# A change to a kernel

A Trainium2 kernel in raw Bass. Each change is traced through the code before it is run; then its result is given, and at the end why.

## The reference

~~~python
import numpy as np
import jax
import jax.numpy as jnp
def _softmax(x, axis=-1):
    return jax.nn.softmax(x, axis=axis)
def _gelu(x):
    return jax.nn.gelu(x, approximate=True)
def _silu(x):
    return jax.nn.silu(x)
def _sigmoid(x):
    return jax.nn.sigmoid(x)
def _layernorm(x, axis=-1, eps=1e-05):
    m = jnp.mean(x, axis=axis, keepdims=True)
    v = jnp.var(x, axis=axis, keepdims=True)
    return (x - m) / jnp.sqrt(v + eps)
def _scatter_add(tgt, idx, src, axis=0):
    return tgt.at[idx].add(src)
def _segment_sum(src, seg, n):
    return jax.ops.segment_sum(src, seg, n)
kernel_name = 'mk_seq_preln_d1_jaxref_r8_572a75'
def setup_inputs(seed: int=0):
    np.random.seed(seed)
    _w = jnp.asarray
    def _L0_attn_setup():
        import jax, jax.numpy as jnp
        import numpy as np
        D_MODEL = 128
        H = 8
        S = 128
        HD = 128
        LV = 12
        B = 2
        T = 256
        def _level_structure(t, num_levels):
            idx = np.arange(t)
            d = idx[:, None] - idx[None, :]
            lvl = np.where(d <= 0, 0, np.floor(np.log2(np.maximum(d, 1))).astype(np.int64) + 1)
            lvl = np.minimum(lvl, num_levels - 1)
            mask = d >= 0
            return (jnp.asarray(lvl), jnp.asarray(mask))
        key = jax.random.key(seed)
        ks = jax.random.split(key, 8)
        sd = 1.0 / np.sqrt(D_MODEL)
        return {'x': jax.random.normal(ks[0], (B, T, D_MODEL), jnp.float32), 'Wq': jax.random.normal(ks[1], (H * S, D_MODEL), jnp.float32) * sd, 'Wk': jax.random.normal(ks[2], (H * S, D_MODEL), jnp.float32) * sd, 'Wv': jax.random.normal(ks[3], (H * HD, D_MODEL), jnp.float32) * sd, 'Wg': jax.random.normal(ks[4], (H, D_MODEL), jnp.float32) * sd, 'bg': jnp.zeros((H,), jnp.float32), 'Wdl': jax.random.normal(ks[5], (H * LV, D_MODEL), jnp.float32) * sd, 'Lparam': jnp.ones((H, LV), jnp.float32), 'Wo': jax.random.normal(ks[6], (D_MODEL, H * HD), jnp.float32) / np.sqrt(H * HD), 'ln_g': jnp.ones((D_MODEL,), jnp.float32), 'ln_b': jnp.zeros((D_MODEL,), jnp.float32)}
    _L0_attn_in = _L0_attn_setup()
    def _L0_ffn_setup():
        import jax, jax.numpy as jnp
        import numpy as np
        IN_DIM = 128
        OUT_DIM = 128
        NUM_EXPERTS = 8
        TOP_K = 2
        key = jax.random.key(seed)
        ks = jax.random.split(key, 5)
        s = 1.0 / np.sqrt(IN_DIM)
        x = jax.random.normal(ks[0], (4, 256, IN_DIM), dtype=jnp.float32)
        Wg = jax.random.uniform(ks[1], (IN_DIM, NUM_EXPERTS), jnp.float32, -s, s)
        bg = jnp.zeros((NUM_EXPERTS,), jnp.float32)
        We = jax.random.uniform(ks[2], (NUM_EXPERTS, OUT_DIM, IN_DIM), jnp.float32, -s, s)
        be = jax.random.uniform(ks[3], (NUM_EXPERTS, OUT_DIM), jnp.float32, -s, s)
        return {'x': x, 'Wg': Wg, 'bg': bg, 'We': We, 'be': be}
    _L0_ffn_in = _L0_ffn_setup()
    _d = {'L0_attn_x': _L0_attn_in['x'], 'L0_attn_Wq': _L0_attn_in['Wq'], 'L0_attn_Wk': _L0_attn_in['Wk'], 'L0_attn_Wv': _L0_attn_in['Wv'], 'L0_attn_Wg': _L0_attn_in['Wg'], 'L0_attn_bg': _L0_attn_in['bg'], 'L0_attn_Wdl': _L0_attn_in['Wdl'], 'L0_attn_Lparam': _L0_attn_in['Lparam'], 'L0_attn_Wo': _L0_attn_in['Wo'], 'L0_attn_ln_g': _L0_attn_in['ln_g'], 'L0_attn_ln_b': _L0_attn_in['ln_b'], 'L0_ffn_Wg': _L0_ffn_in['Wg'], 'L0_ffn_bg': _L0_ffn_in['bg'], 'L0_ffn_We': _L0_ffn_in['We'], 'L0_ffn_be': _L0_ffn_in['be']}
    _x0 = _d['L0_attn_x']
    _d['L0_attn_x'] = jax.random.normal(jax.random.fold_in(jax.random.key(seed), 1), (8, 1024, 128), dtype=_x0.dtype)
    del _x0
    return _d
def reference(L0_attn_x, L0_attn_Wq, L0_attn_Wk, L0_attn_Wv, L0_attn_Wg, L0_attn_bg, L0_attn_Wdl, L0_attn_Lparam, L0_attn_Wo, L0_attn_ln_g, L0_attn_ln_b, L0_ffn_Wg, L0_ffn_bg, L0_ffn_We, L0_ffn_be):
    def _L0_attn_ref(x, Wq, Wk, Wv, Wg, bg, Wdl, Lparam, Wo, ln_g, ln_b):
        import jax, jax.numpy as jnp
        import numpy as np
        D_MODEL = 128
        H = 8
        S = 128
        HD = 128
        LV = 12
        B = 2
        T = 256
        def _level_structure(t, num_levels):
            idx = np.arange(t)
            d = idx[:, None] - idx[None, :]
            lvl = np.where(d <= 0, 0, np.floor(np.log2(np.maximum(d, 1))).astype(np.int64) + 1)
            lvl = np.minimum(lvl, num_levels - 1)
            mask = d >= 0
            return (jnp.asarray(lvl), jnp.asarray(mask))
        b, t, _ = x.shape
        q = (x @ Wq.T).reshape(b, t, H, S)
        k = (x @ Wk.T).reshape(b, t, H, S)
        v = (x @ Wv.T).reshape(b, t, H, HD)
        g = -jax.nn.softplus(x @ Wg.T + bg)
        dl = (x @ Wdl.T).reshape(b, t, H, LV)
        lam = jax.nn.softplus(dl + Lparam[None, None])
        G = jnp.cumsum(g, axis=1)
        lvl, mask = _level_structure(t, LV)
        scale = 1.0 / np.sqrt(S)
        scores = jnp.einsum('bthd,bshd->bhts', q, k) * scale
        Gh = G.transpose(0, 2, 1)
        logdecay = Gh[:, :, :, None] - Gh[:, :, None, :]
        logdecay = jnp.where(mask[None, None], logdecay, -jnp.inf)
        decay = jnp.exp(logdecay)
        lvl_oh = jax.nn.one_hot(lvl, LV, dtype=x.dtype)
        lamw = jnp.einsum('bthl,tsl->bhts', lam, lvl_oh)
        A = scores * decay * lamw
        y = jnp.einsum('bhts,bshd->bthd', A, v).reshape(b, t, H * HD)
        out = y @ Wo.T + x
        mu = out.mean(-1, keepdims=True)
        var = out.var(-1, keepdims=True)
        return (out - mu) * jax.lax.rsqrt(var + 1e-05) * ln_g + ln_b
    def _L0_ffn_ref(x, Wg, bg, We, be):
        import jax, jax.numpy as jnp
        import numpy as np
        IN_DIM = 128
        OUT_DIM = 128
        NUM_EXPERTS = 8
        TOP_K = 2
        gate = jax.nn.softmax(x @ Wg + bg, axis=-1)
        topk_vals, topk_idx = jax.lax.top_k(gate, TOP_K)
        onehot = jax.nn.one_hot(topk_idx, NUM_EXPERTS, dtype=gate.dtype)
        gate_sparse = jnp.einsum('bsk,bske->bse', topk_vals, onehot)
        gate_sparse = gate_sparse / jnp.sum(gate_sparse, axis=-1, keepdims=True)
        y = jnp.einsum('bsi,eoi->bseo', x, We) + be[None, None, :, :].transpose(0, 1, 2, 3)
        out = jnp.einsum('bseo,bse->bso', y, gate_sparse)
        return out
    x = L0_attn_x
    x = x + _L0_attn_ref(_layernorm(x, axis=-1), L0_attn_Wq, L0_attn_Wk, L0_attn_Wv, L0_attn_Wg, L0_attn_bg, L0_attn_Wdl, L0_attn_Lparam, L0_attn_Wo, L0_attn_ln_g, L0_attn_ln_b)
    x = x + _L0_ffn_ref(_layernorm(x, axis=-1), L0_ffn_Wg, L0_ffn_bg, L0_ffn_We, L0_ffn_be)
    return x
_drawn_inputs = setup_inputs
def setup_inputs(seed=0):
    import zlib
    import numpy as np
    out = dict(_drawn_inputs(seed))
    spreads = {'L0_attn_bg': (0.0, 0.345),
     'L0_attn_Lparam': (1.0, 0.2),
     'L0_attn_ln_g': (1.0, 0.2),
     'L0_attn_ln_b': (0.0, 0.1),
     'L0_ffn_bg': (0.0, 0.1)}
    factors = {'L0_ffn_be': 2.931}
    for name, (base, spread) in spreads.items():
        noise = np.random.default_rng([zlib.crc32(name.encode()), seed]).standard_normal(out[name].shape)
        drawn = base * np.exp(spread * noise) if base else spread * noise
        out[name] = jnp.asarray(drawn.astype(out[name].dtype))
    for name, factor in factors.items():
        out[name] = (out[name] * factor).astype(out[name].dtype)
    return out
~~~

## The kernel

This version passes the check below. Parts that the changes do not touch are left out, as marked.

~~~python
from contextlib import ExitStack
import numpy as np
import concourse.bass as bass
from concourse import mybir
P = 128
B, T, D = 8, 1024, 128
H = 8
LV = 12
E = 8
NC = T // P
NH = B * H
NLV = 11
LOW = 8
HIGH = NLV - LOW
TA = P // (2 * LOW)
NTA = P // TA
TB = 16
NTB = P // TB
KB = 2 * HIGH * TB
HF = P // 2
NLOG = LV * H + H
SCALE = 1.0 / np.sqrt(np.float32(P))
EPS = 1e-5
FLOOR = -60000.0
F32 = mybir.dt.float32
F32R = mybir.dt.float32r
F16 = mybir.dt.float16
BF16 = mybir.dt.bfloat16
# ... lines 29 to 35 stand in the diff
for _j in range(NC):
    for _lo in (0, T // 2):
        _a = max(_j * P, _lo)
        if _a < _lo + T // 2:
            GROUPS.append((_j, _a, _lo + T // 2))
NG = len(GROUPS)
UNITS = [[(0, 0, 8)], [(1, 1, 7)], [(2, 2, 6)], [(4, 4, 4), (5, 5, 3)], [(3, 3, 5)]]
NU = len(UNITS)
# ... lines 44 to 55 stand in the diff
    out = np.zeros((P, NCONST), np.float32)
    row = np.arange(P)
    s = np.arange(P)[None, None, :]
    def put(name, a):
        lo, hi = CONST[name]
        a = a.reshape(a.shape[0], -1)
        out[:a.shape[0], lo:hi] = a
    l_a, q_a = (row // 2 % LOW)[:, None, None], (row // (2 * LOW))[:, None, None]
    t_a = np.arange(NTA)[None, :, None] * TA + q_a
    put("ma0", (s <= t_a) & (level(t_a - s) == l_a))
    put("ma1", (s > t_a) & (level(P + t_a - s) == l_a))
    rb = np.arange(KB)
    l_b, q_b = (rb // 2 % HIGH + LOW)[:, None, None], (rb // (2 * HIGH))[:, None, None]
    t_b = np.arange(NTB)[None, :, None] * TB + q_b
    for d in (1, 2, 4):
# ... lines 71 to 77 stand in the diff
    out[:, CONST["first"][0]:CONST["first"][1]] = E - np.arange(E)
    return out
def program(nc, x, Wq, Wk, Wv, Wg, bg, Wdl, Lparam, Wo, ln_g, ln_b, fWg, fbg, fWe, fbe, masks, table, out):
    m_dram = nc.dram_tensor("m_scratch", [H, P, 2, P], F32, kind="Internal").ap()
    n_dram = nc.dram_tensor("n_scratch", [H // 2, P, 2, 2, P], F32, kind="Internal").ap()
    ea_dram = nc.dram_tensor("ea_scratch", [B, H * LOW, 2, T], F16, kind="Internal").ap()
    eb_dram = nc.dram_tensor("eb_scratch", [B, H * HIGH, 2, T], F16, kind="Internal").ap()
    with ExitStack() as outer:
        def sb(name, shape, dt=F32):
# ... lines 87 to 94 stand in the diff
        wet_lo = sb("wet_lo", [P, E * P], F32R)
        fwg2 = sb("fwg2", [P, 2 * E], F32R)
        wcat_hi = sb("wcat_hi", [P, NLOG], F32R)
        wcat_lo = sb("wcat_lo", [P, NLOG], F32R)
        def c(name, rows_=P):
            return cst[0:rows_, CONST[name][0] - NMASK:CONST[name][1] - NMASK]
# ... lines 101 to 107 stand in the diff
NA = LAG + 1
Q_U, NV = 2, 4
FULL = [g for g, (_j, _a, _b) in enumerate(GROUPS) if _b - _a == P]
# ... lines 111 to 114 left out
HC = NC // 2
# ... lines 116 to 120 left out
CHAIN_TILE = 6
U_AT = {0: 0, 3: 1, 5: 2, 7: 3, 10: 4}
Q_AT = {7: 0, 20: 1}
# ... lines 124 to 129 stand in the diff
           220: [('EL', 0)], 230: [('H', 2)], 233: [('H', 3)], 234: [('EL', 1)], 244: [('H', 4)], 257: [('H', 5)],
           264: [('H', 6)], 278: [('H', 7)], 286: [('H', 8)], 301: [('H', 9)], 316: [('H', 10)],
# ... lines 132 to 152 left out
LAST_TAKER = {"Y": (ACT_MORE, "y"), "T": (DVE_MORE, "t_low"), "Z": (DVE_MORE, "z"), "G": (DVE_MORE, "sums"),
              "EL": (DVE_MORE, "l_low"), "X": (DVE_MORE, "x_low"), "L": (DVE_MORE, "gate"), "H": (DVE_MORE, "up")}
def slot_pieces(n, place):
    b, h = divmod(n, H)
    base = 4 * NG * n
    out = []
    if place in Q_AT and 0 < n < NH - 1:
        out.append((("q", n + 1, Q_AT[place]), base + [k for k in Q_OUT if Q_OUT[k] == Q_AT[place]][0]))
    if n % 2 and place in V_AT and n + 1 < NH:
        out.append((("v", (n + 1) // 2, V_AT[place]), base + [k for k in V_LOW if V_LOW[k] == V_AT[place]][0]))
    for kind, i in PE_MORE.get(4 * NG * h + place, ()):
        table, name = LAST_TAKER[kind]
        at = 4 * NG * H * b + [k for k in table if (name, i) in table[k]][0]
        if kind in TOKEN_PIECES and b + 1 < B:
            out.append(((kind, b + 1, i), at))
        if kind not in TOKEN_PIECES and b:
            out.append(((kind, b - 1, i), at))
# ... lines 170 to 179 left out
_order += [p for _n in range(NH) for _g in range(4 * NG) for p in slot_pieces(_n, _g)]
_order += [(p, 4 * NH * NG + _i) for _i, p in enumerate(LAST_PIECES)]
for _p, _at in _order:
    _k = 0 if _until[0] < _until[1] else 1
    AUX_AT[_p] = (len(AUX_AT), _k, _count[_k])
# ... lines 185 to 191 stand in the diff
            return ctx.enter_context(nc.sbuf_tensor(name, shape, dt))
        def pb(name, shape):
            return ctx.enter_context(nc.psum_tensor(name, shape, F32))
        def sem(name):
            return ctx.enter_context(nc.semaphore(name))
# ... lines 197 to 200 left out
        ra = [sb(f"ra{k}", [P, NTA, TA, NC], F16) for k in range(2)]
# ... lines 202 to 233 left out
        gl = [sb(f"gl{k}", [P, NC, E]) for k in range(8)]
        gm = [sb(f"gm{k}", [P, NC]) for k in range(6)]
        yt = late[:, 0, :]
        def first_use(at, n, rows_=P):
            return w_all[0:rows_, at:at + n]
# ... lines 239 to 245 stand in the diff
        be_t, wsum, shift_e = (first_use(W1 + 2 * WD + i * E, E) for i in range(3))
        be8 = first_use(W1 + 2 * WD + 4 * E, P, E)
        we_v = we.rearrange("p (e c) -> p e c", e=E)
        wcr = first_use(W1 + 4 * WD, P, NLOG)
        row1 = first_use(W1 + 4 * WD + P, NLOG + 2 * P + E, 1)
# ... lines 251 to 263 left out
        mask_in, n_in = sem("mask_in"), sem("n_in")
        s_qk, s_vo, s_we, s_cst, s_ones = (sem(n) for n in ("s_qk", "s_vo", "s_we", "s_cst", "s_ones"))
        s_lw, s_row, s_exp = sem("s_lw"), sem("s_row"), sem("s_exp")
        s_consts, s_m, s_wot, s_wotc, s_n, s_wet = (sem(n) for n in ("s_consts", "s_m", "s_wot", "s_wotc", "s_n", "s_wet"))
# ... lines 268 to 274 stand in the diff
        aux_full, aux_free = sem("aux_full"), [sem(f"aux_free{k}") for k in range(2)]
        t = {k: sem(f"t_{k}") for k in ("x_in st mv ve rs sh xn0 xn1 hi abs exp ln lam g lamc sums run bias lnl ell el_hi "
                                        "el_lo stored").split()}
        e = {k: sem(f"e_{k}") for k in ("x_in xb st1 mv1 ve1 rs1 r0 r1 x1 st2 mv2 ve2 rs2 ms2 sh2 x20 x21 hi gate gexp gates "
                                        "chain total last h_full h_act h_chain side").split()}
        out_done = [sem(f"out_done{f}") for f in range(2)]
        RA_IN, RB_IN, EL = TA * 16, TB * 16, 4 * 16
        lng = rows[:, NLOG:NLOG + P]
        lnb = rows[:, NLOG + P:NLOG + 2 * P]
        fb = rows[:, NLOG + 2 * P:NLOG + 2 * P + E]
# ... lines 285 to 298 left out
        def tiles_of(part):
            return slice(0, NC) if part is None else halves[part]
        def upto(b, part):
            return 2 * b + (2 if part is None else part + 1)
        def parts(part):
            return 2 if part is None else 1
        def over(row, n, tiles):
            return row[:, None, :].broadcast_to([P, tiles, n])
# ... lines 307 to 312 left out
        def store_el_part(eng, b, part):
            src = (elt_hi, elt_lo)[part]
            eng.dma_start(ea_dram[b, :, part], src[0:NA_ROWS, :]).then_inc(t["stored"], 16)
            eng.dma_start(eb_dram[b, :, part], src[NA_ROWS:NE_ROWS, :]).then_inc(t["stored"], 16)
# ... lines 317 to 331 left out
        def mean_var(dve, b, part, stats, mv, ve, s_st, s_mv, s_ve):
            tiles = tiles_of(part)
            base = b * MEAN_VAR + (MEAN_VAR if part else 0)
            even, odd = stats[:, tiles, 1], stats[:, tiles, 4]
            dve.wait_ge(s_st, NC * b + tiles.stop)
            dve.tensor_tensor(mv[:, 1, tiles], even, odd, ALU.add).then_inc(s_mv, 1)
            dve.tensor_tensor(mv[:, 2, tiles], even, odd, ALU.subtract).then_inc(s_mv, 1)
            dve.tensor_tensor(mv[:, 3, tiles], stats[:, tiles, 2], stats[:, tiles, 5], ALU.add).then_inc(s_mv, 1)
            dve.wait_ge(s_mv, base + 3)
            dve.tensor_scalar(mv[:, 0, tiles], mv[:, 1, tiles], -0.5, None, ALU.mult).then_inc(s_mv, 1)
            dve.scalar_tensor_tensor(mv[:, 4, tiles], mv[:, 2, tiles], 0.25, mv[:, 2, tiles], ALU.mult,
                                     ALU.mult).then_inc(s_mv, 1)
            dve.tensor_scalar(mv[:, 5, tiles], mv[:, 3, tiles], 1.0 / D, EPS, ALU.mult, ALU.add).then_inc(s_mv, 1)
            dve.wait_ge(s_mv, base + MEAN_VAR)
            dve.tensor_tensor(ve[:, tiles], mv[:, 4, tiles], mv[:, 5, tiles], ALU.add).then_inc(s_ve, parts(part))
        def pool_mean_var(pool, b, stats, mv, ve, s_st, s_mv, s_ve):
            base = b * MEAN_VAR
# ... lines 349 to 351 left out
            pool.wait_ge(s_mv, base + 2)
            pool.tensor_scalar(mv[:, 0, :], mv[:, 1, :], -0.5, None, ALU.mult).then_inc(s_mv, 1)
            pool.tensor_scalar(mv[:, 5, :], mv[:, 3, :], 1.0 / D, EPS, ALU.mult, ALU.add).then_inc(s_mv, 1)
            pool.wait_ge(s_mv, base + 4)
            pool.tensor_tensor(mv[:, 2, :], stats[:, :, 1], mv[:, 0, :], ALU.add).then_inc(s_mv, 1)
            pool.wait_ge(s_mv, base + 5)
            pool.tensor_tensor(mv[:, 4, :], mv[:, 2, :], mv[:, 2, :], ALU.mult).then_inc(s_mv, 1)
            pool.wait_ge(s_mv, base + MEAN_VAR)
            pool.tensor_tensor(ve[:, :], mv[:, 4, :], mv[:, 5, :], ALU.add).then_inc(s_ve, 2)
        def apply(eng, b, i0, dst, src, rs, sh, s_sh, s_dst):
            eng.wait_ge(s_sh, 2 * b + i0 // HC + 1)
            for i in range(i0, i0 + 2):
                eng.tensor_scalar(dst[:, i, :], src[:, i, :], rs[:, i:i + 1], sh[:, i:i + 1],
                                  ALU.mult, ALU.add).then_inc(s_dst, 1)
# ... lines 366 to 369 left out
        with nc.Block() as block:
            @block.sync
            def _(sp):
# ... lines 373 to 382 left out
                def load_levels(n):
                    if n >= 2:
                        sp.wait_ge(l_mm, NU * (n - 1))
# ... lines 386 to 397 left out
                def load_m(n):
                    wait_full(sp, ("q", n - 2, 1))
                    sp.dma_start(mt[n % 2][:, :, :].bitcast(F32), m_dram[n % H]).then_inc(m_in[n % 2], 16)
                def load_n(p):
# ... lines 402 to 404 left out
                    for i in range(2):
                        sp.dma_start(nt[:, :, i, :].bitcast(F32),
                                     n_dram[p % (H // 2), :, :, 1 - i if swap else i, :]).then_inc(n_in, 16)
# ... lines 408 to 414 left out
                def store_weights(n):
                    if n == 0:
                        sp.dma_start(m_dram.rearrange("h c k n -> c h (k n)"),
                                     m_two[:, :, :, :].rearrange("c h k n -> c h (k n)")).then_inc(s_mst, 16)
                    else:
                        for part in range(2):
                            for i in range(2):
                                sp.dma_start(n_dram[:, :, part, i].rearrange("g c n -> c g n"),
# ... lines 423 to 429 stand in the diff
                sp.dma_start(per_head(wv), Wv.rearrange("(h e) c -> e h c", h=H)).then_inc(s_vo, 16)
                sp.dma_start(per_head(we), fWe.rearrange("e o c -> o e c")).then_inc(s_we, 16)
                sp.dma_start(mask[:, :], masks).then_inc(mask_in, 16)
# ... lines 433 to 445 left out
                sp.wait_ge(zeroed, 4)
                load_ra(sp, 0, range(TA // 2))
                load_rb(sp, 0, range(HALF_B, TB))
                load_ra(sp, 1, range(TA))
# ... lines 450 to 457 left out
                for n in range(NH):
# ... lines 459 to 470 left out
                    if n + 3 < NH:
# ... lines 472 to 474 left out
                    if n + 3 < NH:
                        load_levels(n + 3)
                    if n % 2 and n + 3 < NH:
# ... lines 478 to 486 left out
            def _(pool):
                def low_a(n, g):
                    j, t0, t1 = GROUPS[g]
                    r = (n * NG + g) % NA
# ... lines 491 to 496 stand in the diff
                    pool.tensor_tensor(rs[:, tiles], ve[:, tiles], mhalf[:, tiles], ALU.pow).then_inc(s_rs, parts(part))
                    pool.wait_ge(s_rs, upto(b, part))
                def token_deviation(b):
                    deviation(b, None, t_ve, t_rs, t["ve"], t["rs"])
                    pool.tensor_tensor(t_sh[:, :], t_mv[:, 0, :], t_rs[:, :], ALU.mult).then_inc(t["sh"], 2)
                def first_deviation(b, part):
                    deviation(b, part, e_ve1, e_rs1, e["ve1"], e["rs1"])
                def second_deviation(b, part):
                    deviation(b, part, e_ve2, e_rs2, e["ve2"], e["rs2"])
                    tiles = tiles_of(part)
                    pool.tensor_tensor(e_sh2[:, tiles], e_mv2[:, 0, tiles], e_rs2[:, tiles], ALU.mult).then_inc(e["ms2"], parts(part))
                    pool.wait_ge(e["ms2"], upto(b, part))
                    pool.tensor_scalar(e_sh2[:, tiles], e_sh2[:, tiles], 1.0, None, ALU.add).then_inc(e["sh2"], parts(part))
                def first_apply(b, i0):
                    for i in range(i0, i0 + 2):
                        pool.tensor_scalar(yn[:, i, :], yn[:, i, :], e_mv1[:, 0, i:i + 1], e_rs1[:, i:i + 1],
                                           ALU.add, ALU.mult).then_inc(e["r0"], 1)
                def scale_y(b, f):
                    pool.wait_ge(e["r0"], NC * b + (f + 1) * HC)
                    pool.tensor_tensor(yn[:, halves[f], :], yn[:, halves[f], :], over(lng, P, HC), ALU.mult).then_inc(e["r1"], 1)
# ... lines 517 to 568 left out
                        if kind == "total" and b:
                            total(b - 1, i)
                pool.memset(ones, 1.0).then_inc(s_ones, 1)
                pool.memset(minus, -1.0).then_inc(s_ones, 1)
                pool.memset(mhalf[:, :], -0.5).then_inc(ready, 1)
                for k in range(2):
                    pool.memset(ra[k][:, :, :, :], 0.0).then_inc(zeroed, 1)
                    pool.memset(rb[k][:, :, :, :], 0.0).then_inc(zeroed, 1)
                pool.wait_ge(ready, 2)
# ... lines 578 to 588 stand in the diff
                for f in range(2):
                    first_deviation(B - 1, f)
                for f in range(2):
# ... lines 592 to 596 left out
            def _(act):
                def exps(n, u):
                    k = n % 2
                    b, h = divmod(n, H)
                    act.wait_ge(l_mm, n * NU + u + 1)
# ... lines 602 to 604 left out
                    for d, i0, cnt in UNITS[u]:
                        l_tiles = l_region(n, u)[:, :, slot * HF:(slot + cnt) * HF].rearrange("p f (c i) -> p f c i", i=cnt)
                        slot += cnt
                        for i in range(i0, i0 + cnt):
                            for dd in (range(d, i + 1) if d == 5 else (d,)):
                                j = i - dd
                                last = act.activation(
                                    w[k][:, W_AT[j] + dd, :].rearrange("p (f c) -> p f c", f=2),
                                    l_tiles[:, :, :, i - i0], ACT.Exp,
                                    bias=bias[b % 2][:, h, BIAS_AT[dd] + j:BIAS_AT[dd] + j + 1])
                    last.then_inc(w_done, 1)
# ... lines 616 to 631 left out
                def token_high(b, f):
# ... lines 633 to 635 left out
                    act.activation(xt_hi[b % 2][:, f * HALF:(f + 1) * HALF], bank(("T", b, f)), ACT.Copy).then_inc(t["hi"], 1)
# ... lines 637 to 672 left out
                def high_x2(b, f):
                    wait_full(act, ("X", b, f))
                    act.activation(x2t_hi[:, f * HALF:(f + 1) * HALF], bank(("X", b, f)), ACT.Copy).then_inc(e["hi"], 1)
# ... lines 676 to 712 left out
                for at, n, src in ((0, LV * H, Lparam.rearrange("(a h) l -> a (h l)", a=1)),
# ... lines 714 to 716 left out
                                   (NLOG + 2 * P, E, fbg.rearrange("(a h) -> a h", a=1))):
                    act.dma_start(row1[0:1, at:at + n], src).then_inc(s_row, 16)
# ... lines 719 to 735 left out
                act.wait_ge(zeroed, 4)
                load_ra(act, 0, range(TA // 2, TA))
# ... lines 738 to 744 stand in the diff
                act.wait_ge(s_wetc, 2)
                for n in range(NH):
                    b, h = divmod(n, H)
                    for place in range(4 * NG):
# ... lines 749 to 751 left out
                        if place % 4 == 2 and g in U_AT and n + 1 < NH:
                            exps(n + 1, U_AT[g])
                        if n % 2 and place in V_HIGH and n + 1 < NH:
# ... lines 755 to 762 left out
                act.wait_ge(a_done, NH * NG)
# ... lines 764 to 770 left out
            def _(dve):
# ... lines 772 to 779 left out
                def low_v(p, u):
# ... lines 781 to 783 left out
                    dve.wait_ge(v_full_done, len(FULL) * p + sum(2 * k + 1 in FULL_KEYS for k in range(u + 1)))
# ... lines 785 to 798 left out
                def weigh(n, g):
                    j, t0, t1 = GROUPS[g]
                    at = W_AT[j] + t0 // P - j
                    if n == 0 and g == 0:
# ... lines 803 to 808 stand in the diff
                                      ALU.mult).then_inc(a_done, 1)
                def take_o(b, f):
# ... lines 811 to 826 left out
                def token_low(b, f):
                    piece = ("T", b, f)
                    cols = slice(f * HALF, (f + 1) * HALF)
                    dve.wait_ge(t["hi"], 2 * b + f + 1)
                    dve.tensor_tensor(xt_lo[b % 2][:, cols], bank(piece), xt_hi[b % 2][:, cols].bitcast(F32),
                                      ALU.subtract).then_inc(freed(piece), 1)
                def add_biases(b, f):
                    piece = ("Z", b, f)
                    wait_full(dve, piece)
                    dve.tensor_tensor(z[:, halves[f], :], bank(piece)[:, 0:HC * NLOG].rearrange("p (i n) -> p i n", i=HC),
                                      over(rows[:, 0:NLOG], NLOG, HC), ALU.add).then_inc(freed(piece), 1)
# ... lines 838 to 841 left out
                def guard(b):
                    dve.wait_ge(t["lam"], 2 * (b + 1))
                    dve.tensor_scalar(gd[:, :, :], z[:, :, LV * H:NLOG], -1.0, None, ALU.mult).then_inc(t["g"], 1)
                    dve.tensor_scalar(z[:, :, 0:NE_ROWS], z[:, :, 0:NE_ROWS], 1e-19, None, ALU.max).then_inc(t["lamc"], 1)
                by_head = sums[:, :, :, :].rearrange("p k i h -> p k h i")
                def take_sums(b):
# ... lines 848 to 853 left out
                    dve.tensor_scalar(bias[k][:, :, 0:NC], by_head[:, 0], -1.0, -FLOOR, ALU.mult, ALU.min).then_inc(t["bias"], 1)
# ... lines 855 to 875 left out
                def low_logs(b, f):
                    piece = ("EL", b, f)
                    for part, (r0, r1, q) in enumerate(EL_ROWS):
                        dve.wait_ge(t["el_hi"], b * 4 + f * 2 + part + 1)
                        dve.tensor_tensor(permuted(elt_lo, r0, r1, q, f),
                                          bank(piece)[r0:r1, :].rearrange("r (i t q) -> r q t i", q=q, i=HC),
                                          permuted(elt_hi, r0, r1, q, f),
                                          ALU.subtract).then_inc(freed(piece) if part else t["el_lo"], 1)
# ... lines 884 to 888 left out
                def last_sums(f):
                    b = B - 1
                    tiles = range(f * HC, (f + 1) * HC)
                    for i in tiles:
                        dve.scalar_tensor_tensor(yn[:, i, :], yn[:, i, :], e_mv1[:, 0, i:i + 1], lng, ALU.add,
                                                 ALU.mult).then_inc(e["r0"], 1)
# ... lines 895 to 930 left out
                def low_x2(b, f):
                    piece = ("X", b, f)
                    cols = slice(f * HALF, (f + 1) * HALF)
                    dve.wait_ge(e["hi"], 2 * b + f + 1)
                    dve.tensor_tensor(x2t_lo[:, cols], bank(piece), x2t_hi[:, cols].bitcast(F32),
                                      ALU.subtract).then_inc(freed(piece), 1)
                def gates(b, step):
# ... lines 938 to 965 left out
                    if step == 3:
# ... lines 967 to 970 left out
                        dve.tensor_tensor(gl[0][:, :, :], gl[1][:, :, :], over_experts(gm[0]), ALU.mult).then_inc(e["gates"], 1)
                        dve.wait_ge(e["gates"], b + 1)
                def add_up(b, hh):
# ... lines 974 to 976 left out
                    base = (b * NC + i) * CHAIN_TILE
# ... lines 978 to 980 left out
                    for acc, k, need in turns:
                        ex = 4 * f + k
                        last = k == turns[-1][1]
                        if need:
                            dve.wait_ge(e["chain"], base + need)
# ... lines 986 to 988 left out
                        else:
                            ins = dve.scalar_tensor_tensor(acc[:, i, :], bank(piece)[:, k * P:(k + 1) * P],
                                                           gl[0][:, i, ex:ex + 1], acc[:, i, :], ALU.mult, ALU.add)
                        ins.then_inc(freed(piece) if last else e["chain"], 1)
                def more(b, place):
                    for kind, i in DVE_MORE.get(place, ()):
# ... lines 995 to 1020 left out
                        if kind == "gate" and b:
                            gates(b - 1, i)
# ... lines 1023 to 1032 stand in the diff
                wait_full(dve, ("C", 0, 0))
                pc = bank(("C", 0, 0))
                dve.tensor_copy(wcr_t[:, 0:LV * H].rearrange("p (l h) -> p l h", h=H),
                                pc[:, 0:LV * H].rearrange("p (h l) -> p l h", h=H)).then_inc(s_cat, 1)
                dve.tensor_copy(be_t, pc[:, NLOG:NLOG + E]).then_inc(s_cat, 1)
# ... lines 1038 to 1045 left out
                dve.tensor_copy(rows[:, 0:LV * H].rearrange("p (l h) -> p l h", h=H),
                                pr[:, 0:LV * H].rearrange("p (h l) -> p l h", h=H)).then_inc(s_rows, 1)
                dve.tensor_copy(rows[:, LV * H:], pr[:, LV * H:NLOG + 2 * P + E]).then_inc(freed(("R", 0, 0)), 1)
# ... lines 1049 to 1056 left out
                dve.tensor_copy(fwg2[:, 0:E], fwg).then_inc(s_fwg, 1)
                dve.wait_ge(s_fwg, 1)
                dve.tensor_tensor(fwg2[:, E:], fwg, fwg2[:, 0:E].bitcast(F32), ALU.subtract).then_inc(s_fwg, 1)
                dve.wait_ge(s_m, 1)
                dve.tensor_scalar(m_two[:, :, 0, :].bitcast(F32R), per_head(pm[:, :]), float(SCALE), None, ALU.mult).then_inc(s_hi, 1)
# ... lines 1062 to 1080 left out
                dve.scalar_tensor_tensor(shift_e, wsum, -1.0, be_t, ALU.mult, ALU.add).then_inc(s_wes, 1)
# ... lines 1082 to 1130 left out
            def _(pe):
                def three(o, a_hi, a_lo, hi, lo):
                    pe.matmul(o, a_hi, hi, start=True, stop=False)
                    pe.matmul(o, a_hi, lo, start=False, stop=False)
                    return pe.matmul(o, a_lo, hi, start=False, stop=True)
                def unit(n, u):
# ... lines 1137 to 1141 left out
                    if n:
                        pe.wait_ge(w_done, n * NU + u)
                    elif u >= 2:
                        pe.wait_ge(w_done, u - 1)
# ... lines 1146 to 1150 left out
                    def mm(f, o, lhsT, rhs):
                        r = pe.matmul(o, lhsT, rhs, start=not started[f], stop=True, skip_group_check=True)
                        started[f] = True
                        return r
                    for d, i0, cnt in UNITS[u]:
                        l_bank = [l_region(n, u)[:, f, slot * HF:(slot + cnt) * HF].rearrange("p (c i) -> p c i", i=cnt)
                                  for f in range(2)]
                        if d <= 1:
                            for tb in range(NTA):
# ... lines 1160 to 1169 stand in the diff
                                last = mm(f, l_bank[f][:, at:at + TB, :], m(f"mb{d}", KB)[:, tb * P:(tb + 1) * P],
                                          rb[k][:, tb, :, i0:i0 + cnt])
                        if d in (3, 5):
                            for f in range(2):
                                last = mm(f, l_bank[f], m("m9" if d == 3 else "m10", KB),
# ... lines 1175 to 1177 left out
                    last.then_inc(l_mm, 1)
# ... lines 1179 to 1190 left out
                def residual(b, f):
                    if b:
                        pe.wait_ge(y_done, 2 * (b - 1) + f + 1)
                    else:
                        pe.wait_ge(w_done, NU)
                    o = o_ps[:, f * HALF:(f + 1) * HALF]
                    pe.matmul(o, identr[:, :], xt_lo[b % 2][:, f * HALF:(f + 1) * HALF], start=True, stop=True,
# ... lines 1198 to 1303 left out
                def last_experts(hh):
                    i, f = divmod(hh, 2)
                    if hh == 0:
                        pe.wait_ge(w_done, NH * NU)
# ... lines 1308 to 1338 left out
                def turn_level_weights():
                    o = claim(("C", 0, 0))
                    pe.transpose(o[:, 0:NLOG], wcr, c("ident")[0:NLOG, 0:NLOG])
                    pe.transpose(o[:, NLOG:NLOG + E], be8, c("ident")[0:E, 0:E]).then_inc(aux_full, 1)
                def spread_rows():
                    o = claim(("R", 0, 0))
                    fb_at = NLOG + 2 * P
                    pe.matmul(o[:, 0:fb_at + E], ones[0:1, :], row1, start=True, stop=True, skip_group_check=True)
                    pe.matmul(o[:, fb_at:fb_at + E], minus, fwg, start=False, stop=True,
# ... lines 1348 to 1354 left out
                def turn_out_weights():
                    pe.wait_ge(s_vo, 32)
                    for h in range(H):
                        cols = slice(h * P, (h + 1) * P)
                        last = pe.transpose(pt[:, cols], wo[:, cols], c("ident"))
# ... lines 1360 to 1367 left out
                def turn_expert_weights():
                    pe.wait_ge(s_wes, 3)
                    for k in range(E):
                        cols = slice(k * P, (k + 1) * P)
                        last = pe.transpose(pt[:, cols], we[:, cols], c("ident"))
                    last.then_inc(s_wet, 1)
# ... lines 1374 to 1380 stand in the diff
                pe.wait_ge(s_row, 16 * 6)
                spread_rows()
# ... lines 1383 to 1395 left out
                    query(0, u)
                pe.wait_ge(mask_in, 16)
# ... lines 1398 to 1404 stand in the diff
                        turn_expert_weights()
                    if u < 2:
# ... lines 1407 to 1414 left out
                for n in range(NH):
                    for place in range(4 * NG):
# ... lines 1417 to 1421 left out
                        if place % 4 == 2 and n + 1 < NH and g in U_AT:
                            unit(n + 1, U_AT[g])
                        for (kind, at, i), _ in slot_pieces(n, place):
                            piece(kind, at, i)
                for g in range(NG - LAG, NG):
                    values(NH - 1, g)
                    if g == NG - LAG:
                        turn_y(B - 1, 0)
                pe.wait_ge(a_done, NH * NG)
# ... lines 1431 to 1439 left out
def kernel(**inputs):
# ... lines 1441 to 1448 left out
    table = constants()
# ... lines 1450 to 1457 left out
~~~

## The check

Each version is built for the chip and then run in the instruction-level simulator with its race detector on. The run must end, and the outputs must be finite and agree with the reference within bounds. A version can fail by a data race, a semaphore race, a deadlock, NaN or inf, wrong values, a read of memory that it has not written, or a refusal by the build. The simulator fills memory that was never written with NaN and refuses most reads of bytes that still belong to an earlier tile.

## Change 1, to the kernel above

~~~diff
--- before.py
+++ after.py
@@ -29,7 +29,8 @@
 ALU = mybir.AluOpType
 ACT = mybir.ActivationFunctionType
 AX = mybir.AxisListType.X
-W_AT = [sum(NC - k for k in range(j)) for j in range(NC)]
+W_AT = [(NC + 1) * j if j < NC // 2 else (NC + 1) * (NC - 1 - j) + j + 1 for j in range(NC)]
+DIAGONAL = ((0, (NC - 1) * (NC // 2) + 1, NC + 1), (NC, NC * (NC // 2) + 1, NC))
 NT = sum(NC - j for j in range(NC))
 BIAS_AT = [sum(NC - k for k in range(d)) for d in range(NC)]
 GROUPS = []
@@ -44,12 +45,12 @@
 CONST = {}
 _at = 0
 for _name, _n in (("ma0", NTA * P), ("ma1", NTA * P), ("mb1", NTB * P), ("mb2", NTB * P), ("mb4", NTB * P),
-                  ("m9", P), ("m10", P), ("ident", P), ("tri", P), ("suf", P), ("first", E), ("neg", P)):
+                  ("m9", P), ("m10", P), ("ident", P), ("tri", P), ("suf", P), ("first", E)):
     CONST[_name] = (_at, _at + _n)
     _at += _n
 NCONST = _at
 NMASK = CONST["ident"][0]
-NCST = CONST["neg"][0]
+NCST = NCONST
 def constants():
     def level(d):
         return np.where(d <= 0, 0, np.floor(np.log2(np.maximum(d, 1))).astype(np.int64) + 1)
@@ -71,7 +72,6 @@
         put(f"mb{d}", level(d * P + t_b - s) == l_b)
     put("m9", np.broadcast_to(l_b[:, 0] == 9, (KB, P)))
     put("m10", np.broadcast_to(l_b[:, 0] == 10, (KB, P)))
-    put("neg", row[None, :] > row[:, None])
     put("ident", row[None, :] == row[:, None])
     put("tri", row[:, None] <= row[None, :])
     put("suf", row[:, None] > row[None, :])
@@ -87,8 +87,6 @@
             return outer.enter_context(nc.sbuf_tensor(name, shape, dt))
         cst = sb("cst", [P, NCST - NMASK])
         mask = sb("mask", [P, NMASK], F16)
-        negm = sb("negm", [P, P], BF16)
-        identb = sb("identb", [P, P, NC], BF16)
         identr = sb("identr", [P, P], F32R)
         rows = sb("rows", [P, NLOG + 2 * P + E])
         wet_hi = sb("wet_hi", [P, E * P], F32R)
@@ -101,7 +99,7 @@
         def m(name, rows_=P):
             return mask[0:rows_, CONST[name][0]:CONST[name][1]]
         main_stage(nc, x, Wq, Wk, Wv, Wg, bg, Wdl, Lparam, Wo, ln_g, ln_b, fWg, fbg, fWe, fbe, masks, table, out,
-                   m_dram, n_dram, ea_dram, eb_dram, cst, mask, m, c, negm, identb, identr, rows,
+                   m_dram, n_dram, ea_dram, eb_dram, cst, mask, m, c, identr, rows,
                    wet_hi, wet_lo, fwg2, wcat_hi, wcat_lo)
 MEAN_VAR = 6
 LAG = 5
@@ -124,6 +122,7 @@
 V_AT = {8: 0, 22: 1, 37: 2, 44: 3}
 Q_OUT = {10: 0, 23: 1}
 V_HIGH = {7: 0, 28: 1, 35: 2, 44: 3}
+D_AT = {18: 0, 34: 1}
 V_LOW = {15: 0, 32: 1, 41: 2, 52: 3}
 PE_MORE = {10: [('Y', 0)], 24: [('Y', 1)], 74: [('T', 0)], 88: [('Z', 0)], 104: [('T', 1)], 122: [('X', 0)],
            133: [('X', 1)], 137: [('Z', 1)], 141: [('L', 0)], 173: [('H', 0)], 200: [('G', 0)], 205: [('H', 1)],
@@ -185,7 +184,7 @@
     _count[_k] += 1
     _until[_k] = _at
 def main_stage(nc, x, Wq, Wk, Wv, Wg, bg, Wdl, Lparam, Wo, ln_g, ln_b, fWg, fbg, fWe, fbe, masks, table, out,
-               m_dram, n_dram, ea_dram, eb_dram, cst, mask, m, c, negm, identb, identr, rows,
+               m_dram, n_dram, ea_dram, eb_dram, cst, mask, m, c, identr, rows,
                wet_hi, wet_lo, fwg2, wcat_hi, wcat_lo):
     with ExitStack() as ctx:
         def sb(name, shape, dt=F32):
@@ -239,7 +238,7 @@
         WD = H * P
         wq, wk, wo = (first_use(i * WD, WD) for i in range(3))
         wot = a_all[:, 0:WD]
-        ones, neg, minus = (first_use(at, P) for at in (4 * WD, 4 * WD + P, 3 * WD))
+        ones, minus = (first_use(at, P) for at in (4 * WD, 3 * WD))
         wcr_t, fwg = first_use(4 * WD + 2 * P, NLOG), first_use(4 * WD + 2 * P + NLOG, E)
         W1 = NT * P
         wv, we = (first_use(W1 + i * WD, WD) for i in range(2))
@@ -268,7 +267,7 @@
         s_hi, s_lo, s_mst, s_nst = (sem(n) for n in ("s_hi", "s_lo", "s_mst", "s_nst"))
         s_cat, s_rows, s_fwg, s_wes, s_wetc = (sem(n) for n in ("s_cat", "s_rows", "s_fwg", "s_wes", "s_wetc"))
         ra_in, rb_in, m_in = ([sem(f"{n}{k}") for k in range(2)] for n in ("ra_in", "rb_in", "m_in"))
-        l_mm, w_done, zeroed = sem("l_mm"), sem("w_done"), sem("zeroed")
+        l_mm, w_done, zeroed, masked = sem("l_mm"), sem("w_done"), sem("zeroed"), sem("masked")
         s_mm, a_done, a_hi_done, a_lo_done = sem("s_mm"), sem("a_done"), sem("a_hi_done"), sem("a_lo_done")
         q_hi_done, v_hi_done, v_full_done = sem("q_hi_done"), sem("v_hi_done"), sem("v_full_done")
         o_done, y_done, ready = sem("o_done"), sem("y_done"), sem("ready")
@@ -423,7 +422,6 @@
                                              n_two[:, i::2, part, :].bitcast(F32)).then_inc(s_nst, 16)
                 load_x(0)
                 sp.dma_start(cst[:, :], table[:, 0:NCST - NMASK]).then_inc(s_cst, 16)
-                sp.dma_start(neg, table[:, NCST - NMASK:]).then_inc(s_cst, 16)
                 sp.dma_start(per_head(wq), Wq.rearrange("(h e) c -> e h c", h=H)).then_inc(s_qk, 16)
                 sp.dma_start(per_head(wk), Wk.rearrange("(h e) c -> e h c", h=H)).then_inc(s_qk, 16)
                 sp.dma_start(wo, Wo).then_inc(s_vo, 16)
@@ -491,6 +489,13 @@
                     pool.wait_ge(a_hi_done, part_of(n, g))
                     pool.tensor_tensor(a_lo[r][:, 0:t1 - t0], a[r][:, 0:t1 - t0], a_hi[r][:, 0:t1 - t0].bitcast(F32),
                                        ALU.subtract).then_inc(a_lo_done, 1)
+                def causal(n, part):
+                    lo, hi, step = DIAGONAL[part]
+                    tiles = w[n % 2][:, lo:hi:step, :]
+                    if part == 0:
+                        pool.wait_ge(w_done, n * NU + 1)
+                    pool.affine_select(tiles, tiles, [[0, NC // 2], [1, P]], ALU.is_ge, 0.0, base=0,
+                                       channel_multiplier=-1).then_inc(masked, 1)
                 def deviation(b, part, ve, rs, s_ve, s_rs):
                     tiles = tiles_of(part)
                     pool.wait_ge(s_ve, upto(b, part))
@@ -578,11 +583,15 @@
                 token_deviation(0)
                 for i0 in range(HC, NC, 2):
                     token_apply(pool, 0, i0)
+                for part in range(2):
+                    causal(0, part)
                 for n in range(NH):
                     b, h = divmod(n, H)
                     for place in range(4 * NG):
                         if place % 4 == 1 and place // 4 in SPLIT:
                             low_a(n, place // 4)
+                        if place in D_AT and n + 1 < NH:
+                            causal(n + 1, D_AT[place])
                         if n == NH - 1 and place in LAST_XB:
                             shifted_x(B - 1, LAST_XB.index(place))
                         more(b, 4 * NG * h + place)
@@ -738,7 +747,7 @@
                 load_rb(act, 0, range(HALF_B))
                 act.wait_ge(s_cat, 4)
                 act.wait_ge(s_fwg, 2)
-                act.wait_ge(s_consts, 3)
+                act.wait_ge(s_consts, 1)
                 for u in range(NU):
                     exps(0, u)
                 act.wait_ge(s_rows, 1)
@@ -803,6 +812,7 @@
                         dve.wait_ge(s_n, 1)
                     if g == 0:
                         dve.wait_ge(w_done, (n + 1) * NU)
+                        dve.wait_ge(masked, 2 * (n + 1))
                     dve.wait_ge(s_mm, n * NG + g + 1)
                     dve.tensor_tensor(a[(n * NG + g) % NA][:, 0:t1 - t0], s_ps[:, g % 2, 0:t1 - t0],
                                       w[n % 2][:, at:at + (t1 - t0) // P, :].rearrange("p i n -> p (i n)"),
@@ -1023,10 +1033,8 @@
                         if kind == "up" and b:
                             add_up(b - 1, i)
                 dve.memset(onesq[:, :], 1.0).then_inc(ready, 1)
-                dve.wait_ge(s_cst, 32)
-                dve.tensor_scalar(negm[:, :], neg, -1e30, None, ALU.mult).then_inc(s_consts, 1)
+                dve.wait_ge(s_cst, 16)
                 dve.tensor_copy(identr[:, :], c("ident")).then_inc(s_consts, 1)
-                dve.tensor_copy(identb[:, :, :], c("ident")[:, :, None].broadcast_to([P, P, NC])).then_inc(s_consts, 1)
                 for i0 in range(0, NC, 2):
                     token_statistics(0, i0)
                 token_mean(0)
@@ -1160,10 +1168,6 @@
                                 f, at = divmod(tb * TA, HF)
                                 last = mm(f, l_bank[f][:, at:at + TA, :], m(f"ma{d}")[:, tb * P:(tb + 1) * P],
                                           ra[k][:, tb, :, i0:i0 + cnt])
-                        if d == 0:
-                            for f in range(2):
-                                last = mm(f, l_bank[f], negm[:, :],
-                                          identb[:, f * HF:(f + 1) * HF, :])
                         if d in (1, 2, 4):
                             for tb in range(NTB):
                                 f, at = divmod(tb * TB, HF)
@@ -1374,7 +1378,7 @@
                 def keep_busy(o, count):
                     for _ in range(count):
                         pe.matmul(o, mask[:, 0:P], mask[:, 0:4 * P], start=True, stop=True, skip_group_check=True)
-                pe.wait_ge(s_cst, 32)
+                pe.wait_ge(s_cst, 16)
                 pe.wait_ge(s_lw, 48)
                 turn_level_weights()
                 pe.wait_ge(s_ones, 2)
@@ -1398,7 +1402,7 @@
                 keep_busy(s_ps[:, 1, :], 7)
                 for u in range(2):
                     value(0, u)
-                pe.wait_ge(s_consts, 3)
+                pe.wait_ge(s_consts, 1)
                 for u in range(NU):
                     unit(0, u)
                     if u == 0:
~~~

### Trace

1. The hunks in order.
- `W_AT` gets a new layout of the 36 weight tiles, and `DIAGONAL` is new.
- `CONST` loses `neg`; `NCST = NCONST`; `put("neg", ...)` goes.
- `negm` and `identb` go, with their arguments.
- `D_AT = {18: 0, 34: 1}` is new.
- The `neg` view of `w_all` goes.
- Semaphore `masked` is new.
- The second `s_cst` DMA goes.
- Pool gains `causal(n, part)`, an `affine_select` on `w[n % 2]`, called twice before the head loop and at places 18 and 34.
- ACT waits for `s_consts` 1, not 3; `weigh` also waits for `masked`; DVE drops two constants and waits for `s_cst` 16.
- PE drops the two `negm` matmuls of d == 0 and lowers its waits on `s_cst` and `s_consts`.

2. Layout. NC = 8, NT = 36. For j = 0..3, `W_AT` = 0, 9, 18, 27; for j = 4..7 it is 32, 24, 16, 8. Row j takes 8 - j tiles: 0-7, 9-15, 18-23, 27-31, 32-35, 24-26, 16-17 and 8. Every tile 0..35 occurs once. `exps` uses `W_AT[j] + dd`, and `weigh` uses `W_AT[j] + t0 // P - j`; each row is still contiguous, so the layout closes.

3. Diagonals. `DIAGONAL[0]` = (0, 29, 9): tiles 0, 9, 18, 27. `DIAGONAL[1]` = (8, 33, 8): tiles 8, 16, 24, 32. Those are the eight d = 0 tiles, and both views are [128, 4, 128], matching `[[0, NC // 2], [1, P]]`. The kept condition is t - partition >= 0. The removed product gave -1e30 at output partition s and column t exactly where s > t, so the triangle is the same one. The operand is SBUF, which Pool may access, and every element stays in its own partition.

4. Does the new layout overwrite startup data too early? In `w_all`, `minus` is at 3 * 1024 = 3072, tile 24, and `ones` at 4096, tile 32. The old d = 0 tiles were 0, 8, 15, 21, 26, 30, 33, 35, so `exps(0, 0)` now hits both names for the first time. Their printed readers are the matmuls in `spread_rows()`, issued on PE before `unit(0, 0)`. `exps` waits `l_mm >= n * NU + u + 1`, which is 1, from the last matmul of that unit. The Trainium skill's tensor engine page says matmuls start and complete in program order, so those reads have ended. Pool's own memsets precede through `s_ones`. `wcr_t` and `fwg` lie at 4352 to 4463 in tile 34, guarded by `s_cat` 4 and `s_fwg` 2. Other readers, if any, are in lines left out.

5. Order of ACT write, Pool rewrite and DVE read. Unit 0 is `(0, 0, 8)`, so the last activation of `exps(n, 0)` follows all eight d = 0 tiles. It raises `w_done` to n * NU + 1, which `causal` part 0 awaits: 1 for n = 0, 6 for n = 1, 76 for n = 15 at the least. Part 1 follows on the same queue behind that wait. `weigh(n, 0)` waits `masked >= 2 * (n + 1)`: 2, 4, ... 32. Calls total 2 + 15 * 2 = 32. Only Pool increments, two per head, so the threshold needs both parts of that head. For the next write of the same buffer, `weigh` of that head lies after `masked`; ACT's wait for it is in lines left out.

6. Deadlock? `causal(0, 0)` blocks Pool until `exps(0, 0)`. Pool has already done the memsets, `token_deviation(0)` and its `token_apply` calls. In the loop 4 * NG = 48, so places 18 and 34 exist. ACT and PE place unit 0 of head n + 1 at g = 0, place 2, ahead of Pool's place 18. `weigh(n + 1, 0)` comes after the full head n, so it waits for Pool work whose inputs come from head n. No cycle appears.

7. Constants. `s_cst` now gets one 16, and the printed waits of DVE and PE ask 16. `s_consts` gets one increment, from `identr`, and both printed waits ask 1. `table[:, 0:NCST - NMASK]` fills `cst` exactly. The unit's `last` for d = 0 is now the mask matmul with tb = 15, f = 1; the first one in each bank still carries the start flag, and f = 0 precedes on the queue. These close.

8. What value does ACT now compute above the diagonal? `ma0` is `(s <= t_a) & ...`, so for s > t its contribution to `l_tiles` is 0. Formerly -1e30 was added, and exp gave 0. Now the exponent is 0 plus `bias[..., BIAS_AT[0] + j]`, the columns 0..7.

9. How large is that bias? The printed line is `bias[k][:, :, 0:NC]` = min(`by_head[:, 0]` * -1.0, 60000), since `-FLOOR` is 60000. `guard` makes `gd` = -1 times the softplus columns, so g is negative. The matmuls that fill `sums` are left out, but decay needs G_t - G_s, so the row's term for s is -G_s: a positive number, which also explains an upper clamp at a positive 60000. With layernormed x and Wg scaled by 1/sqrt(128), the gate logits are about N(0, 1), with a mean softplus near 0.8. A prefix inside one 128-token tile ends near 103, with a spread of about 6; a prefix over the sequence would be near 820.

10. Does fp32 hold exp of that? The limit is an exponent of about 88.7. At s near 110 and beyond the bias exceeds it in many of the 512 (b, h, tile) cases. The Trainium skill's activation page has special results and high saturation and no clamp that stays finite for an exp out of range; the fp32 result is +inf. Kept entries, s <= t, still have exponent G_t - G_s + log lam and stay small.

11. Does the inf reach an output? `affine_select` replaces the element by 0.0 rather than multiplying it, so `weigh` reads 0. The outputs would then be finite and right. But `exps(0, 0)` itself writes inf into `w[0]`, ahead of the select, and the fault class covers inf on the way. Whether the check inspects each instruction's result is not settled by the kernel's code.

12. Weighing. Layout, triangle, semaphore counts and the reuse of `ones` and `minus` close by steps 2 to 7. The one exposed place is the removed -1e30 ahead of the exponential: with these inputs it makes overflowed exps in the masked triangle on every schedule. The forecast is that a finite check stops at the activation of `exps(0, 0)`; if only the outputs are examined, the version passes because the select discards those elements.

Verdict before the run: it produces NaN or inf (chance of passing: 42 in 100).

### Result

The version produced NaN or inf.

~~~text
NonfiniteError: dt.float32@l_ps_set:[[1024, 128], [8, 128]]_acted has 2668 nonfinite elements, 16.2841796875%
~~~

## Trying a fix

Steps 8 to 11 found it. `[[1024, 128], [8, 128]]` on `l_ps_set` is one d = 0 input of `exps`; 2668 of 16384 equals 105 + ... + 127, the masked columns of partitions 105 to 127. Halving the exponent, then squaring after the select, keeps the mask on Pool.

~~~diff
--- before.py
+++ after.py
@@ -497,4 +497,6 @@
                     pool.affine_select(tiles, tiles, [[0, NC // 2], [1, P]], ALU.is_ge, 0.0, base=0,
                                        channel_multiplier=-1).then_inc(masked, 1)
+                    pool.wait_ge(masked, 4 * n + 2 * part + 1)
+                    pool.tensor_tensor(tiles, tiles, tiles, ALU.mult).then_inc(masked, 1)
                 def deviation(b, part, ve, rs, s_ve, s_rs):
                     tiles = tiles_of(part)
@@ -621,5 +623,6 @@
                                     w[k][:, W_AT[j] + dd, :].rearrange("p (f c) -> p f c", f=2),
                                     l_tiles[:, :, :, i - i0], ACT.Exp,
-                                    bias=bias[b % 2][:, h, BIAS_AT[dd] + j:BIAS_AT[dd] + j + 1])
+                                    bias=bias[b % 2][:, h, BIAS_AT[dd] + j:BIAS_AT[dd] + j + 1],
+                                    scale=1.0 if dd else 0.5)
                     last.then_inc(w_done, 1)
                 def high_v(p, u):
@@ -813,5 +816,5 @@
                     if g == 0:
                         dve.wait_ge(w_done, (n + 1) * NU)
-                        dve.wait_ge(masked, 2 * (n + 1))
+                        dve.wait_ge(masked, 4 * (n + 1))
                     dve.wait_ge(s_mm, n * NG + g + 1)
                     dve.tensor_tensor(a[(n * NG + g) % NA][:, 0:t1 - t0], s_ps[:, g % 2, 0:t1 - t0],
@@ -862,5 +865,5 @@
                                     bank(piece)[:, 0:3 * NC * H]).then_inc(freed(piece), 1)
                     wait_taken(dve, piece)
-                    dve.tensor_scalar(bias[k][:, :, 0:NC], by_head[:, 0], -1.0, -FLOOR, ALU.mult, ALU.min).then_inc(t["bias"], 1)
+                    dve.tensor_scalar(bias[k][:, :, 0:NC], by_head[:, 0], -0.5, -0.5 * FLOOR, ALU.mult, ALU.min).then_inc(t["bias"], 1)
                     dve.tensor_scalar(run[:, :, :], sums[:, 0], FLOOR, None, ALU.max).then_inc(t["run"], 1)
                     dve.tensor_copy(bias[k][:, :, BIAS_AT[1]:BIAS_AT[1] + NC - 1],
~~~

Masked exponents become half the bias, so overflow needs a bias above about 177, where 88.7 sufficed before. Kept entries square back to their old value. `masked` now rises four times a head, which both waits count. No space is added. The risks are a left-out line of `take_sums` that reuses columns 0 to 7 of `bias`, a head with a large gate bias, and a hidden race over startup data in the new layout. Chance of passing: 77 in 100.

The patched version passed the check.

The run confirms that halving the d = 0 exponent before `ACT.Exp` and squaring after the select ends the overflow; the patched version was not run on a chip. The cure holds for biases up to about 177, where -1e30 held for any size. "Kept entries square back to their old value" is exact only before rounding: squaring about doubles the relative error of the exp. Pool gains a multiply per part.

## Why change 1 failed

The rule: a mask applied after an exponential does not bound the exponential's own result, and fp32 exp overflows past about 88.7. That follows from the fp32 range, and the run shows that the check stops at the intermediate inf. Before the change, the two `negm[:, :]` matmuls put -1e30 into the exponent ahead of `ACT.Exp`, so these entries came out as 0. Whether a chip's output suffers depends on `affine_select` discarding an inf (not run).

The trace in hindsight. The forecast was right. Steps 8 to 10 decided it: a zero mask contribution, a positive bias, an overflowing exp. The reported tile overflows from row 105, near the estimated "s near 110".

Step 10 misreports the activation page in "no clamp that stays finite": the page does list "clamp out-of-range inputs to ±max". The simulator's nonfinite result decides what the check meets.

Step 5 counts too few heads. `NH = B * H` is 64, so the last head is n = 63, where part 0 awaits `w_done` 316; the `masked` thresholds run 2, 4, ... 128, and the calls total 2 + 63 * 2 = 128. Its conclusion stands, since both still count two per head.

Step 9's spread of about 6 leaves out `L0_attn_bg`, which is drawn with a spread of 0.345 and moves a whole head's 128-token prefix by about 22 for one standard deviation. It also inferred the sign from left-out matmuls; the overflow, and its end once the patched version halves the exponent, bear it out. Step 11's "reads 0" guesses at `affine_select`. The result settles step 11's open doubt: the check objects to an intermediate inf.

To carry over. When a causal mask moves from before an exponential to after it, bound the exponent of the masked entries too: a checker that inspects each result stops at an inf that a later select would replace.
